# A change to a kernel

A Trainium2 kernel in raw Bass. Each change is traced through the code before it is run; then its result is given, and at the end why.

## The inputs

The reference program's inputs, by name, type and shape:

~~~text
x: float32 [32, 128, 128]
ctx_1024: float32 [32, 128, 128]
mask_BxS2_if1: int32 [32, 128]
mask_BxS2_ik1: int32 [32, 128]
L0_xattn_W0: float32 [128, 128]
L0_xattn_W1: float32 [128, 128]
L0_ffn_router_w: float32 [8, 128]
L0_ffn_w1: float32 [8, 512, 128]
L0_ffn_b1: float32 [8, 512]
L0_ffn_w2: float32 [8, 128, 512]
L0_ffn_b2: float32 [8, 128]
L1_xattn_Wq: float32 [128, 128]
L1_xattn_bq: float32 [128]
L1_xattn_Wk: float32 [128, 128]
L1_xattn_bk: float32 [128]
L1_xattn_Wv: float32 [128, 128]
L1_xattn_bv: float32 [128]
L1_xattn_Wp: float32 [128, 128]
L1_xattn_bp: float32 [128]
L1_ffn_router_w: float32 [8, 128]
L1_ffn_router_b: float32 [8]
L1_ffn_W: float32 [8, 128, 256]
L1_ffn_V: float32 [8, 128, 256]
L1_ffn_W_out: float32 [8, 256, 128]
L2_xattn_ln1_w: float32 [128]
L2_xattn_ln1_b: float32 [128]
L2_xattn_ln2_w: float32 [128]
L2_xattn_ln2_b: float32 [128]
L2_xattn_Wq: float32 [128, 1024]
L2_xattn_Wkv: float32 [128, 2048]
L2_xattn_Wo: float32 [1024, 128]
L2_ffn_gate_w: float32 [128, 8]
L2_ffn_gate_up_w: float32 [8, 128, 512]
L2_ffn_down_w: float32 [8, 256, 128]
L3_xattn_Wq_w: float32 [128, 128]
L3_xattn_Wq_b: float32 [128]
L3_xattn_Wk_w: float32 [128, 128]
L3_xattn_Wk_b: float32 [128]
L3_ffn_gate_w: float32 [128, 8]
L3_ffn_w1: float32 [8, 128, 512]
L3_ffn_b1: float32 [8, 512]
L3_ffn_w2: float32 [8, 512, 128]
L3_ffn_b2: float32 [8, 128]
~~~

## The kernel

This version passes the check below. Parts that the changes do not touch are left out, as marked.

~~~python
from contextlib import ExitStack
import concourse.bass as bass
from concourse import mybir
import numpy as np
ALU = mybir.AluOpType
ACT = mybir.ActivationFunctionType
AX = mybir.AxisListType
F32 = mybir.dt.float32
BF16 = mybir.dt.bfloat16
I32 = mybir.dt.int32
U32 = mybir.dt.uint32
F32R = mybir.dt.float32r
P = 128
B = 32
G = 4
NG = B // G
E = 8
H1 = 512
EPS = 1e-5
# ... lines 20 to 39 left out
class Steps:
    def __init__(self, counter, names):
        self.base, self.names = counter.value, names
        self.counter, self.seen = counter, 0
    def tick(self, name):
        assert self.names[self.seen % len(self.names)] == name, (name, self.names[self.seen % len(self.names)])
        self.seen += 1
        return 1
    def at(self, turn, name):
        return turn * len(self.names) + (self.base + self.names.index(name) + 1)
    def close(self, turns):
        assert self.names == [] or (self.seen and self.seen % len(self.names) == 0), (self.seen, len(self.names))
        self.counter.value = self.base + turns * len(self.names)
class Chain:
    def __init__(self, eng):
        self.eng = eng
    def link(self, ins=None):
        self.eng.drain()
class Counter:
    def __init__(self, sem):
        self.sem, self.value = sem, 0
# ... lines 61 to 71 left out
def build(nc, A, out):
    with ExitStack() as top:
        names = set()
        def sb_in(ctx, name, shape, dt=F32):
            while name in names:
                name += "_"
            names.add(name)
            return ctx.enter_context(nc.sbuf_tensor(name, shape, dt))
        def sb(name, shape, dt=F32):
            return sb_in(top, name, shape, dt)
        def counter(name):
            return Counter(top.enter_context(nc.semaphore(name)))
        ps = top.enter_context(nc.psum_tensor("psum_banks", [P, 8, 512], F32))
        bank = [ps[:, i, :] for i in range(8)]
        X = sb("x_rows", [P, B, P])
        PAIRED = sb("paired_rows", [P, 2 * B * P])
        XN = PAIRED[:, 0:B * P].rearrange("p (t d) -> p t d", d=P)
        Y1 = PAIRED[:, B * P:2 * B * P].rearrange("p (t d) -> p t d", d=P)
        YY = PAIRED[:, :].rearrange("p (t k d) -> p t k d", k=2, d=P)
# ... lines 91 to 112 left out
        WT = sb("mix_weights", [P, 2, B])
# ... lines 114 to 120 left out
        ctx_rstd = sb("ctx_rstd", [P, B])
# ... lines 122 to 143 left out
        dve_done = counter("dve_done")
# ... lines 145 to 172 left out
        pairs_staged = counter("pairs_staged")
        pairs_combined = counter("pairs_combined")
        latents_normed = counter("latents_normed")
        context_normed = counter("context_normed")
# ... lines 177 to 182 stand in the diff
        tail_kept = counter("tail_kept")
        logits_made = counter("logits_made")
        logits_read = counter("logits_read")
        y_turned = counter("y_turned")
# ... lines 187 to 189 left out
        def group(t, g):
            return t[:, bass.ds(g * G, G), :]
        def flat(ap):
            return ap.rearrange("p a d -> p (a d)")
# ... lines 194 to 202 left out
        with ExitStack() as ph:
            block = ph.enter_context(nc.Block())
            @block.sync
            def _(sp):
                sp.dma_start(mask_i, A["mask_BxS2_if1"]).then_inc(mask_words.sem, 16)
                for w in range(W):
                    sp.dma_start(group(X, w), group_rows("x", 0, w)).then_inc(x_loaded[w].sem, 16)
# ... lines 210 to 213 left out
            def _(pool):
                for c in stream_counters:
                    pool.drain().then_inc(c[3].sem, 1)
# ... lines 217 to 239 left out
            def _(dve):
                for c in stream_counters:
                    dve.drain().then_inc(c[2].sem, 1)
                dve.memset(ones[:, :], 1.0)
                dve.memset(braw[:, :], 0.0).then_inc(dve_done.sem, 1)
                dve.wait_ge(mask_words.sem, 16)
                dve.tensor_scalar(mask_b, mask_i, 0.0, MASKED, ALU.is_equal, ALU.mult).then_inc(mask_made.sem, 1)
            @block.tensor
            def _(pe):
                for c in stream_counters:
                    pe.drain().then_inc(c[0].sem, 1)
            @block.scalar
            def _(act):
                for c in stream_counters:
                    act.drain().then_inc(c[1].sem, 1)
# ... lines 255 to 258 left out
        dve_done.value, pool_done.value = 1, 4
# ... lines 260 to 262 left out
        def load_the_rest(sp, bsp, mbf, mraw):
            def load(dst, src, by_element=False, c=loaded):
                sp.dma_start(dst, src, allow_slow_non_contiguous=by_element).then_inc(c.sem, 16)
                c.value += 16
            for w in range(W):
# ... lines 268 to 270 left out
                sp.dma_start(group(X, W + w), group_rows("x", 1, w)).then_inc(x_loaded[w].sem, 16)
# ... lines 272 to 300 left out
            bias_stored.value = 16 * (3 * (len(BIAS_PARTS) + 1) + 1)
            sp.wait_ge(bias_stored.sem, bias_stored.value)
            sp.dma_start(rows3[:, :], bias_dram[:, :]).then_inc(rows_loaded.sem, 16)
            sp.wait_ge(loaded.sem, loaded.value)
# ... lines 305 to 314 stand in the diff
        def refine_scales(ch, dve, rstd, work):
            half, sq = work[:, 0, :], work[:, 1, :]
            ch.link(dve.tensor_tensor(sq, rstd, rstd, ALU.mult))
# ... lines 318 to 324 stand in the diff
            for w in range(W):
                if here:
                    here(w)
                for j in range(G):
                    dve.bn_stats(st["stats"][:, w * G + j, :], src(w)(j))
            ch.link()
            for j in range(W * G):
                dve.bn_aggr(st["mv"][:, j, :], st["stats"][:, j, :])
# ... lines 333 to 339 left out
                    ins = dve.tensor_scalar(dst(w)(j), src(w)(j), st["mv"][:, n, 0:1], st["rstd"][:, n:n + 1],
                                            ALU.subtract, ALU.mult)
# ... lines 342 to 354 left out
        def combine(dve, ch, g, layer):
            slots = CHOICES[layer]
            for k in range(slots):
                for j in range(G):
                    t = g * G + j
                    xt = flat(X[:, bass.ds(t, 1), :])
# ... lines 361 to 363 left out
        def x_tile(g):
            return lambda j: flat(X[:, bass.ds(g * G + j, 1), :])
# ... lines 366 to 374 left out
        def tail_norms(dve, ch, i, SS, st, T, free=None):
# ... lines 376 to 418 left out
        def carve(big, at, shape):
            n = int(np.prod(shape[1:]))
            v = big[:, at:at + n]
            return v.rearrange("p (a b) -> p a b", b=shape[2]) if len(shape) == 3 else v
# ... lines 423 to 426 left out
        def attention_0():
            with ExitStack() as ph:
# ... lines 429 to 451 left out
                def _(pool):
# ... lines 453 to 455 left out
                    def body(w, i, S, t, more):
# ... lines 457 to 462 left out
                        pool.tensor_tensor(flat(t["xu"][:, :, :]), flat(t["u"][:, :, :]), flat(group(X, g)), ALU.add).then_inc(S.pool.sem, S.POOL.tick("x_and_u"))
# ... lines 464 to 467 left out
                    pool.tensor_scalar(mbf[:, 1, :], mraw[:, 1, :], 0.0, MASKED, ALU.is_equal, ALU.mult).then_inc(masks_split_made.sem, 1)
                    pool.tensor_copy(bsp[:, 0, :], braw[:, :]).then_inc(bias_split_made.sem, 1)
                    pool.drain()
                    pool.tensor_tensor(bres[:, 0, :], braw[:, :], bsp[:, 0, :], ALU.subtract)
                    pool.drain()
                    pool.tensor_copy(bsp[:, 1, :], bres[:, 0, :]).then_inc(bias_split_made.sem, 1)
                    pool.drain()
                    pool.tensor_tensor(bres[:, 1, :], bres[:, 0, :], bsp[:, 1, :], ALU.subtract)
                    pool.drain()
# ... lines 477 to 518 left out
                def _(act):
                    def body(w, i, S, t):
# ... lines 521 to 528 left out
                        for h in range(2):
# ... lines 530 to 538 left out
                            act.copy(flat(t["probsT"]), B_[:, :]).then_inc(S.act.sem, S.ACT.tick(f"p_turned{h}"))
# ... lines 540 to 544 left out
                def _(dve):
                    ch = Chain(dve)
                    def body(w, i, S, t):
                        g, A_ = i * W + w, t["A"]
                        for h in range(2):
                            dve.wait_ge(S.pe.sem, S.PE.at(i, f"scores{h}"))
                            dve.tensor_reduce(t["nmax"][:, h, :], A_[:, :].rearrange("p (j l) -> p j l", j=G), AX.X, ALU.max, negate=True).then_inc(S.dve.sem, S.DVE.tick(f"max{h}"))
# ... lines 552 to 558 left out
                            for j in range(G):
                                dst, add = (t["u"][:, j, :], t["u"][:, j, :]) if h == 0 else (x_tile(g)(j), t["xu"][:, j, :])
# ... lines 561 to 586 left out
        def route(layer, top, capacity):
            n_tiles = {0: TILES_TOP2, 1: TILES_CAP, 2: TILES_TOP2, 3: TILES_TOP1}[layer]
            with ExitStack() as ph:
# ... lines 590 to 597 left out
                keep = sb_in(ph, "kept", [P, 2, B])
# ... lines 599 to 629 left out
                def _(pool):
                    def eight(i, s, first):
                        pool.wait_ge(tiles_marked.sem, i + (marked0 + 1))
                        pool.tensor_tensor(hot_tile[:, s, :, :], hot_tile[:, s, :, :].bitcast(F32),
                                           pair_row[:, :, :].rearrange("p b k -> p (b k)")[:, bass.ds(i * EIGHT, EIGHT)].unsqueeze(2).to_broadcast([P, EIGHT, n_tiles]),
                                           ALU.mult).then_inc(pairs_made.sem, 1)
# ... lines 636 to 638 left out
                def _(dve):
# ... lines 640 to 652 left out
                    if top == 2:
                        dve.tensor_tensor(ohb[:, :, :], oh[:, 0, :, :], oh[:, 1, :, :], ALU.add).then_inc(dve_done.sem, 1)
# ... lines 655 to 732 left out
                def _(act):
# ... lines 734 to 738 left out
                    if layer == 0:
                        for i in range(TURNED):
# ... lines 741 to 746 left out
                            else:
                                n, step = 256 if i == 17 else 512, HB if i < 8 else 512
                                dst = (SETA1, SETA2, flat(wsmall[:, 2:8, :]))[i // 8]
                                act.copy(dst[:, (i % 8) * step:(i % 8) * step + n], bank[2 + i % 6][:, 0:n]).then_inc(act_done.sem, 1)
                    if layer == 1:
                        for i in range(MADE):
# ... lines 753 to 756 left out
                            else:
                                k = i - 6
                                dst = (wqk if k < 4 else wvo)[:, :, :].rearrange("p (q i r) d -> p q i r d", q=2, r=2)[:, k % 4 // 2, :, k % 2, :]
# ... lines 760 to 813 left out
        def experts(layer):
# ... lines 815 to 825 left out
            with ExitStack() as ph:
                xr = sb_in(ph, "tile_rows", [P, SLOTS, P])
                xt = sb_in(ph, "tile_turned", [P, 2, P])
# ... lines 829 to 956 left out
                def _(dve):
                    if weights_here:
                        dve.wait_ge(weights_here.sem, weights_here.value)
                    if layer == 3:
                        dve.tensor_copy(W1[:, :].rearrange("p (e f) -> p e f", f=HB)[:, :, H1:HB], late_b1[:, :].rearrange("p (e c) -> p e c", e=E))
                        dve.drain()
                    if not gated:
                        dve.wait_ge(b2_loaded.sem, b2_here)
                    def step(k, u):
                        j, s = k - 1, (u - 1) % SLOTS
                        if not gated and exists(j):
# ... lines 968 to 970 left out
                            dve.tensor_tensor(yo[:, s, :], bank[6 + s % 2][:, 0:P], b2[:, bass.ds(off, P)], ALU.add).then_inc(expert_kept.sem, 1)
                        j, s = k + 2, (u + 2) % SLOTS
                        if exists(j):
# ... lines 974 to 976 left out
                            dve.tensor_copy(xt[:, s % 2, :], bank[s % 2][:, 0:P]).then_inc(rows_turned_kept.sem, 1)
                            if not fixed:
                                dve.tensor_copy(w1[:, s % 4, :], W1[:, bass.ds(off, WIDE)]).then_inc(weights_placed.sem, 1)
                        j, s = k + 1, (u + 1) % 2
                        if gated and exists(j):
                            dve.wait_ge(gates_kept.sem, j + (gates_kept.value + 1))
                            dve.wait_ge(hidden_made.sem, j * PARTS + (hidden_made.value + 2))
                            dve.tensor_tensor(hidT[:, s, :], hidden_bank(s, 1)[:, 0:2 * P], gat[:, s, :], ALU.mult).then_inc(hidden_kept.sem, 1)
# ... lines 985 to 1007 left out
        def gather_group(pool, g, top):
            for t in range(g * G, (g + 1) * G):
                for k in range(top):
                    dst = (XN, Y1)[k]
                    pool.indirect_dma_start(dst[:, t, :], None, ys[0:TILES_TOP2 * P, :], bass.IndirectOffsetOnAxis(ap=POS[:, k, t:t + 1], axis=0)).then_inc(gathered[g % 2].sem, 16)
        def group_is_here(pool, g, top):
            pool.wait_ge(gathered[g % 2].sem, gathered[g % 2].value + 16 * G * top * (g // 2 + 1))
            pool.sem_inc(rows_here.sem, 1)
# ... lines 1016 to 1019 left out
        def load_pairs(sp, layer):
            top = CHOICES[layer]
            dst = YY if top == 2 else XN
            src = ys[0:top * B * P, :].rearrange("(t p k) d -> p t k d", p=P, k=2) if top == 2 else ys[0:B * P, :].rearrange("(t p) d -> p t d", p=P)
            for i in range(TURNS):
                for w in range(W):
# ... lines 1026 to 1028 left out
                    sp.dma_start(dst[:, at], src[:, at]).then_inc(pairs_here[w].sem, 16)
# ... lines 1030 to 1035 left out
        def load_expert_weights(sp, layer):
# ... lines 1037 to 1048 left out
            for dst, src in srcs:
                sp.dma_start(dst, src).then_inc(done.sem, 16)
            done.value += 16 * len(srcs)
        def combine_and_store(layer):
            with nc.Block() as block:
# ... lines 1054 to 1062 left out
                def _(dve):
                    ch = Chain(dve)
                    with dve.Fori(0, TURNS) as i:
                        for w in range(W):
# ... lines 1067 to 1071 left out
                            dve.sem_inc(combined.sem, 1)
                @block.sync
                def _(sp):
                    with sp.Fori(0, NG) as g:
                        sp.wait_ge(combined.sem, g + 1)
                        sp.dma_start(out[bass.ds(g * G, G), :, :].rearrange("t p d -> p t d"), group(X, g)).then_inc(stored.sem, 16)
                    sp.wait_ge(stored.sem, 16 * NG)
# ... lines 1079 to 1088 left out
        def attention_1(layer_before):
            with ExitStack() as ph:
# ... lines 1091 to 1128 left out
                def _(dve):
# ... lines 1130 to 1134 left out
                    def soft_heads(i, S, t, src, name, at):
                        dst, red = t[name], t["red"]
                        dve.wait_ge(S.pe.sem, S.PE.at(i, name))
                        ch.link(dve.tensor_reduce(red[:, at, :], heads(src), AX.X, ALU.max))
                        dve.tensor_tensor(heads(dst), heads(src), wide(red[:, at, :]), ALU.subtract).then_inc(S.dve.sem, S.DVE.tick(f"{name}_less"))
# ... lines 1140 to 1143 left out
                        dve.tensor_tensor(heads(dst), heads(dst), wide(red[:, at + 1, :]), ALU.mult).then_inc(S.dve.sem, S.DVE.tick(f"{name}_soft"))
                        yield
                    def body(w, i, S, t):
# ... lines 1147 to 1150 left out
                        dve.tensor_tensor(t["kvm"][:, :, P:VX], B_[:, 0:G].unsqueeze(2).to_broadcast([P, G, 16]),
                                          blocks[:, P:VX].unsqueeze(1).to_broadcast([P, G, 16]), ALU.mult).then_inc(S.dve.sem, S.DVE.tick("kv_masked"))
# ... lines 1153 to 1157 left out
                        dve.tensor_tensor(o, o, t["q"], ALU.add).then_inc(S.dve.sem, S.DVE.tick("o"))
# ... lines 1159 to 1174 left out
                def _(act):
                    def body(w, i, S, t):
                        g, A_, B_ = i * W + w, t["A"], t["B"]
                        def keep(step, name, dst):
                            act.wait_ge(S.pe.sem, S.PE.at(i, step))
                            act.copy(flat(t[dst][:, :, :]), B_[:, :]).then_inc(S.act.sem, S.ACT.tick(name))
# ... lines 1181 to 1250 left out
        def attention_2(layer_before):
            assert layer_before in SCATTERED
            with ExitStack() as ph:
# ... lines 1254 to 1256 left out
                probs = carve(flat(XN[:, :, :]), 0, [P, 2 * 4, 256]).rearrange("p (s h) k -> p s h k", s=2)
                probsT = [sb_in(ph, f"probs_turned_{n}", [P, 2, 2, 512], F32R) for n in ("hi", "lo")]
                queries = [sb_in(ph, f"queries_{n}", [P, 4, P], F32R) for n in ("hi", "lo")]
                mixed = carve(flat(XN[:, :, :]), 2048, [P, 2 * 4, P]).rearrange("p (s h) q -> p s h q", s=2)
                nmax = sb_in(ph, "neg_max2", [P, 2, 4])
                sums = sb_in(ph, "sums2", [P, 2, 4])
                rinv = sb_in(ph, "rinv2", [P, 2, 4])
                staged = sb_in(ph, "staged_pairs", [P, G, 2, P])
                latents = sb_in(ph, "latents_normed", [P, G, P])
# ... lines 1266 to 1273 stand in the diff
                FIRST, LAST = -3, UNITS + 1
                STEPS = LAST - FIRST + 1
# ... lines 1276 to 1282 stand in the diff
                @block.sync
                def _(sp):
                    pair_rows = ys[0:2 * B * P, :].rearrange("(t p k) d -> p t k d", p=P, k=2)
                    normed = xn.rearrange("(t p) d -> p t d", p=P)
                    def stage(n):
                        if n:
                            sp.wait_ge(pairs_combined.sem, n)
                        sp.dma_start(staged[:, :, :, :], pair_rows[:, n * G:(n + 1) * G]).then_inc(pairs_staged.sem, 16)
                    def store(n):
                        sp.wait_ge(tail_ready.sem, n + 1)
                        sp.dma_start(normed[:, n * G:(n + 1) * G, :], tail[:, :, :]).then_inc(tail_stored.sem, 16)
                        sp.wait_ge(tail_stored.sem, 16 * (n + 1))
# ... lines 1295 to 1297 left out
                    sp.dma_start(flat(Y1[:, 0:16, :]).rearrange("p (c d) -> p c d", d=P), A["L2_ffn_down_w"].rearrange("e (c p) d -> p (e c) d", p=P)).then_inc(weights_a.sem, 16)
# ... lines 1299 to 1307 left out
                def norm_there(i):
                    return not isinstance(i, int) or 0 <= i < NG - 1
                def tail_there(i):
                    return not isinstance(i, int) or 1 <= i < NG
                def signal(eng, S, sem, name, ins):
                    (ins or eng.drain()).then_inc(sem.sem, S.tick(name))
# ... lines 1314 to 1325 left out
                def place(i, c):
                    b = i * G + c // 4
                    return b, c // 4 % 2, c % 4, i * CYCLE + c
                @block.gpsimd
                def _(pool):
                    def copy(b, s):
                        y = flat(KVT[:, bass.ds(b, 1), :])
                        pool.tensor_copy(yparts[:, 2 * s, :], y)
                        pool.tensor_copy(flat(ycopy[:, :, :]), y)
                        pool.drain()
# ... lines 1336 to 1345 stand in the diff
                        if there(m + 1):
                            p = (u + 1) % 2
# ... lines 1348 to 1365 stand in the diff
                    b2, u2 = batch_unit(b, u, 2)
                    b3, u3 = batch_unit(b, u, 3)
                    b0, u0 = batch_unit(b, u, -2)
                    s2, s1 = (s + (u + 2) // 4) % 2, (s + (u - 1) // 4) % 2
                    def turn_probs(c):
                        if not there(m):
                            return None
                        for h in range(4):
                            ins = pe.transpose(bank[T_BANK][:, h * P:(h + 1) * P], probs[:, par, h, c * P:(c + 1) * P], ident[:, :])
                        return ins
                    if isinstance(m, int) and m == FIRST:
                        pe.wait_ge(dve_done.sem, D.base)
                    else:
                        pe.wait_ge(dve_done.sem, at(D, m - 1, "probs_lo_1"))
# ... lines 1380 to 1383 left out
                    if there(m + 2):
                        if u2 == 0:
                            pe.wait_ge(pool_done.sem, b2 + (pool_done.value + 1))
                        for h in range(4):
                            for k, (q, y) in enumerate(PARTS):
                                ins = pe.matmul(bank[S_BANKS[par] + h // 2][:, (h % 2) * 256:(h % 2 + 1) * 256], queries[q][:, h, :], yparts[:, 2 * s2 + y, :],
                                                start=(k == 0), stop=(k == 2))
                    signal(pe, PEs, pe_done, "scores", ins)
                    if u == 2 and there(m + 2):
                        if not (isinstance(b, int) and b < 1):
                            pe.wait_ge(y_added.sem, b + y_added.value)
# ... lines 1395 to 1402 stand in the diff
                        pe.wait_ge(logits_read.sem, i)
                    ins = None
                    if there(m + 3):
                        for h in range(4):
                            ins = pe.matmul(bank[Q_BANK][:, h * P:(h + 1) * P], wqk[:, 4 * u3 + h, :], flat(KVT[:, bass.ds(b3, 1), P:2 * P]), start=True, stop=True)
                    signal(pe, PEs, pe_done, "queries", ins)
                    if there(m):
                        pe.wait_ge(dve_done.sem, at(D, m, "probs_lo_0"))
                    signal(pe, PEs, pe_done, "probs_turned_1", turn_probs(1))
                    ins = None
                    if there(m - 1):
                        pe.wait_ge(dve_done.sem, at(D, m - 1, "mixed_kept"))
# ... lines 1415 to 1422 left out
                    if there(m - 2):
                        pe.wait_ge(dve_done.sem, at(D, m - 1, "mixed_kept"))
                        if u0 == 0 and not (isinstance(b0, int) and b0 == 0):
                            pe.wait_ge(y_added.sem, b0 + y_added.value)
                        for h in range(4):
# ... lines 1428 to 1439 stand in the diff
                        pe.wait_ge(tail_ready.sem, i)
                        turn_group(pe, bank[Q_BANK], tile_in(tail)).then_inc(tail_turned_made.sem, 1)
                    if c == 12 and tail_there(i):
# ... lines 1443 to 1447 left out
                def keep_turned(act, n, bank_, src, dst, at_):
                    act.wait_ge(src.sem, n + 1)
                    act.activation(KVT[:, bass.ds(n * G, G), dst:dst + P], bank[bank_][:, :].rearrange("p (j d) -> p j d", d=P), ACT.Identity,
                                   scale=cols[:, at_:at_ + 1], bias=cols[:, at_ + 1:at_ + 2]).then_inc(turned_kept.sem, 1)
# ... lines 1452 to 1454 left out
                def act_step(act, i, c):
                    b, s, u, m = place(i, c)
                    par = u % 2
                    def keep(n, made, bank_, dst, name):
                        ins = None
                        if there(n):
# ... lines 1461 to 1473 stand in the diff
                    keep(m + 3, "queries", Q_BANK, flat(queries[0][:, :, :]), "queries_hi")
                    keep(m, "probs_turned_1", T_BANK, probsT[0][:, par, 1, :], "probs_hi_1")
                    ins = None
                    if there(m + 2):
                        act.wait_ge(dve_done.sem, at(D, m, "max"))
                        for h in range(4):
                            ins = act.activation(probs[:, par, h, :], bank[S_BANKS[par] + h // 2][:, (h % 2) * 256:(h % 2 + 1) * 256], ACT.Exp,
                                                 bias=nmax[:, par, h:h + 1], accum_out=sums[:, par, h:h + 1])
                    signal(act, ACs, act_done, "exp", ins)
                def add_rows(dve, b, m):
# ... lines 1484 to 1553 stand in the diff
                    def keep_rest(n, hi_made, bank_, hi, lo, name):
                        ins = None
                        if there(n):
                            dve.wait_ge(act_done.sem, at(ACs, m, hi_made))
                            ins = dve.tensor_tensor(lo, bank[bank_][:, :], hi.bitcast(F32), ALU.subtract)
# ... lines 1559 to 1575 stand in the diff
                        ins = dve.tensor_reduce(nmax[:, par, :], ps[:, S_BANKS[par]:S_BANKS[par] + 2, :].rearrange("p r (h k) -> p (r h) k", k=256), AX.X, ALU.max, negate=True)
                    signal(dve, D, dve_done, "max", ins)
                    if u == 2 and there(m + 2):
                        dve.wait_ge(y_hi.sem, b + (y_hi.value + 2))
                        dve.tensor_tensor(yrows[:, 2 * (1 - s) + 1, :], bank[Y_BANK][:, 0:2 * P], yrows[:, 2 * (1 - s), :].bitcast(F32), ALU.subtract).then_inc(y_kept.sem, 1)
                    keep_rest(m + 3, "queries_hi", Q_BANK, flat(queries[0][:, :, :]), flat(queries[1][:, :, :]), "queries_lo")
                    keep_rest(m, "probs_hi_1", T_BANK, probsT[0][:, par, 1, :], probsT[1][:, par, 1, :], "probs_lo_1")
                    ins = None
                    if there(m - 1):
# ... lines 1585 to 1590 stand in the diff
                    turn_group(pe, bank[Q_BANK], tile_in(context)).then_inc(context_turned.sem, 1)
                    pe.wait_ge(latents_normed.sem, 1)
                    turn_group(pe, bank[Z_BANK], tile_in(latents)).then_inc(latents_turned.sem, 1)
                    pe.wait_ge(turned_kept.sem, 2)
                    all_steps(pe_step)(pe)
                    pe.wait_ge(tail_ready.sem, NG)
                    turn_group(pe, bank[Q_BANK], tile_in(tail)).then_inc(tail_turned_made.sem, 1)
                    pe.wait_ge(tail_kept.sem, NG)
                    tail_logits(pe)
                @block.scalar
                def _(act):
                    keep_turned(act, 0, Q_BANK, context_turned, 0, 2)
                    keep_turned(act, 0, Z_BANK, latents_turned, P, 4)
                    all_steps(act_step)(act)
                    keep_tail(act, NG - 1)
# ... lines 1606 to 1617 stand in the diff
                for c in (pool_done, y_turned, y_hi, y_kept, y_added):
                    c.value += B
                weights_a.value += 16
        def attention_3(layer_before):
            SCALE = float(P) ** -0.5
            with ExitStack() as ph:
# ... lines 1624 to 1678 left out
                def _(act):
                    def body(w, i, S, t):
# ... lines 1681 to 1696 left out
                        act.copy(flat(t["probsT"]), B_[:, :]).then_inc(S.act.sem, S.ACT.tick("p_turned"))
# ... lines 1698 to 1702 left out
                def _(dve):
                    ch = Chain(dve)
                    def body(w, i, S, t):
# ... lines 1706 to 1708 left out
                        dve.tensor_scalar(t["nmax"][:, :], t["nmax"][:, :], SCALE, None, ALU.mult).then_inc(S.dve.sem, S.DVE.tick("max"))
# ... lines 1710 to 1714 left out
                        for j in range(G):
                            xt = x_tile(g)(j)
# ... lines 1717 to 1757 left out
~~~

## The check

Each version is built for the chip and then run in the instruction-level simulator with its race detector on. The run must end, and the outputs must be finite and agree with the reference within bounds. A version can fail by a data race, a semaphore race, a deadlock, NaN or inf, wrong values, a read of memory that it has not written, or a refusal by the build. The simulator fills memory that was never written with NaN and refuses most reads of bytes that still belong to an earlier tile.

## Change 1, to the kernel above

~~~diff
--- before.py
+++ after.py
@@ -177,6 +177,7 @@
         latents_turned = counter("latents_turned")
         context_turned = counter("context_turned")
         turned_kept = counter("turned_kept")
+        scales_made = counter("scales_made")
         tail_ready = counter("tail_ready")
         tail_stored = counter("tail_stored")
         tail_turned_made = counter("tail_turned_made")
@@ -305,10 +306,9 @@
         rows_loaded.value, weights_b.value = 16, 32
         R_SMALL = 0
         R_ROUTER = R_SMALL + 4 * P
-        def seed_scales(ch, dve, var, rstd, work, factor=1.0, term=EPS):
+        def seed_scales(ch, dve, rstd, work):
             half, sq = work[:, 0, :], work[:, 1, :]
             bits = work[:, 2, :].bitcast(I32)
-            ch.link(dve.tensor_scalar(sq, var, factor, term, ALU.mult, ALU.add))
             dve.tensor_scalar(half, sq, -0.5, None, ALU.mult)
             ch.link(dve.tensor_scalar(bits, sq.bitcast(I32), 1, None, ALU.logical_shift_right))
             ch.link(dve.tensor_scalar(rstd.bitcast(I32), bits, -1.0, RSQRT_SEED, ALU.mult, ALU.add))
@@ -318,7 +318,8 @@
             ch.link(dve.tensor_tensor(sq, sq, half, ALU.mult))
             ch.link(dve.scalar_tensor_tensor(rstd, sq, 1.5, rstd, ALU.add, ALU.mult))
         def norm_scales(ch, dve, var, rstd, work):
-            seed_scales(ch, dve, var, rstd, work)
+            ch.link(dve.tensor_scalar(work[:, 1, :], var, EPS, None, ALU.add))
+            seed_scales(ch, dve, rstd, work)
             for _ in range(3):
                 refine_scales(ch, dve, rstd, work)
         def norm_all(dve, ch, st, src, dst, signal, free=None, here=None):
@@ -1266,8 +1267,10 @@
                 context = sb_in(ph, "context_normed", [P, G, P])
                 tail = sb_in(ph, "tail_rows2", [P, G, P])
                 tail_turned = sb_in(ph, "tail_turned2", [P, G, P])
-                n_stats, n_mv, n_rstd, n_work = (sb_in(ph, f"latent_{n}", sh) for n, sh in (("stats", [P, G, 6]), ("mv", [P, G, 2]), ("rstd", [P, G]), ("work", [P, 3, G])))
-                t_stats, t_mv, t_rstd, t_work = (sb_in(ph, f"tail2_{n}", sh) for n, sh in (("stats", [P, G, 6]), ("mv", [P, G, 2]), ("rstd", [P, G]), ("work", [P, 3, G])))
+                row_stats_, row_mv, row_rstd, row_work = (sb_in(ph, f"rows2_{n}", sh) for n, sh in (("stats", [P, 2, G, 6]), ("mv", [P, 2 * G, 2]), ("rstd", [P, 2 * G]), ("work", [P, 3, 2 * G])))
+                scale_of = sb_in(ph, "scale_of_rows", [P, 2, B])
+                group_scale = sb_in(ph, "group_scale", [P, 3, G])
+                weighted = carve(flat(Y1[:, :, :]), 16 * P, [P, G, P])
                 lg, mx, ix = sb_in(ph, "lg2", [P, G, E]), sb_in(ph, "mx2", [P, G, E]), sb_in(ph, "ix2", [P, G, E], U32)
                 UNITS = 4 * B
                 CYCLE = 16
@@ -1276,7 +1279,7 @@
                 S_BANKS, T_BANK, Z_BANK, Q_BANK, Y_BANK = (0, 2), 4, 5, 6, 7
                 PEs = Steps(pe_done, ["probs_turned_0", "scores", "queries", "probs_turned_1", "mixed", "out"])
                 ACs = Steps(act_done, ["probs_hi_0", "queries_hi", "probs_hi_1", "exp"])
-                D = Steps(dve_done, ["inverse", "probs_lo_0", "max", "queries_lo", "probs_lo_1", "mixed_kept"])
+                D = Steps(dve_done, ["probs_lo_0", "inverse", "max", "queries_lo", "probs_lo_1", "mixed_kept"])
                 SCALED = Steps(probs_scaled, ["scaled"])
                 PARTS = ((0, 0), (0, 1), (1, 0))
                 block = ph.enter_context(nc.Block())
@@ -1336,10 +1339,50 @@
                         pool.tensor_tensor(yparts[:, 2 * s + 1, :], y, yparts[:, 2 * s, :].bitcast(F32), ALU.subtract).then_inc(pool_done.sem, 1)
                     def norm_context(n):
                         at_ = bass.ds(n * G, G)
+                        pool.tensor_copy(group_scale[:, 0, :], ctx_rstd[:, at_])
+                        pool.drain()
                         pool.tensor_tensor(context[:, :, :], CT[:, at_, :], ctx_mv[:, at_, 0:1].to_broadcast([P, G, P]), ALU.subtract)
                         pool.drain()
-                        ins = pool.tensor_tensor(context[:, :, :], context[:, :, :], ctx_rstd[:, at_].unsqueeze(2).to_broadcast([P, G, P]), ALU.mult)
+                        ins = pool.tensor_tensor(context[:, :, :], context[:, :, :], group_scale[:, 0, :].unsqueeze(2).to_broadcast([P, G, P]), ALU.mult)
                         ins.then_inc(context_normed.sem, 1)
+                    def add_pairs(n, k):
+                        at_ = bass.ds(n * G, G)
+                        pool.tensor_copy(group_scale[:, 1, :], WT[:, k, at_])
+                        pool.drain()
+                        pool.tensor_tensor(weighted[:, :, :], staged[:, :, k, :], group_scale[:, 1, :].unsqueeze(2).to_broadcast([P, G, P]), ALU.mult)
+                        pool.drain()
+                        return pool.tensor_tensor(X[:, at_, :], X[:, at_, :], weighted[:, :, :], ALU.add)
+                    def scale_rows(n, half, dst):
+                        at_, own = bass.ds(n * G, G), slice(half * G, (half + 1) * G)
+                        pool.tensor_copy(group_scale[:, 2, :], scale_of[:, half, at_])
+                        pool.drain()
+                        pool.tensor_tensor(dst[:, :, :], X[:, at_, :], row_mv[:, own, 0:1].to_broadcast([P, G, P]), ALU.subtract)
+                        pool.drain()
+                        return pool.tensor_tensor(dst[:, :, :], dst[:, :, :], group_scale[:, 2, :].unsqueeze(2).to_broadcast([P, G, P]), ALU.mult)
+                    def norm_part(n, c):
+                        if c in (1, 2):
+                            if c == 1:
+                                pool.wait_ge(pairs_staged.sem, n * 16 + 16)
+                            ins = add_pairs(n, c - 1)
+                            if c == 2:
+                                ins.then_inc(pairs_combined.sem, 1)
+                            else:
+                                pool.drain()
+                        if c == 5:
+                            if not (isinstance(n, int) and n == 0):
+                                pool.wait_ge(context_turned.sem, n)
+                            norm_context(n)
+                        if c == 9:
+                            pool.wait_ge(scales_made.sem, n + 1)
+                            if not (isinstance(n, int) and n == 0):
+                                pool.wait_ge(latents_turned.sem, n)
+                            scale_rows(n, 0, latents).then_inc(latents_normed.sem, 1)
+                    def tail_part(n, c):
+                        if c == 10:
+                            pool.wait_ge(scales_made.sem, n + 3)
+                            if isinstance(n, int) and n >= NG - 2:
+                                pool.wait_ge(tail_stored.sem, 16 * n)
+                            scale_rows(n, 1, tail).then_inc(tail_ready.sem, 1)
                     def step(eng, i, c):
                         b, s, u, m = place(i, c)
                         ins = None
@@ -1348,18 +1391,21 @@
                             pool.wait_ge(dve_done.sem, at(D, m, "inverse"))
                             ins = pool.tensor_tensor(probs[:, p, :, :], probs[:, p, :, :], rinv[:, p, :].unsqueeze(2).to_broadcast([P, 4, 256]), ALU.mult)
                         signal(pool, SCALED, probs_scaled, "scaled", ins)
-                        if c == 1 and norm_there(i):
-                            pool.wait_ge(context_turned.sem, i + 1)
-                            norm_context(i + 1)
+                        if norm_there(i):
+                            norm_part(i + 1, c)
+                        if tail_there(i):
+                            tail_part(i - 1, c)
                         if u == 0 and there(m) and not (isinstance(b, int) and b + 1 >= B):
                             pool.wait_ge(y_turned.sem, b + (y_turned.value + 1))
                             if c == 12:
                                 pool.wait_ge(turned_kept.sem, i * 2 + 4)
                             copy(b + 1, 1 - s)
-                    norm_context(0)
+                    for c in range(10):
+                        norm_part(0, c)
                     pool.wait_ge(turned_kept.sem, 2)
                     copy(0, 0)
                     all_steps(step)(pool)
+                    tail_part(NG - 1, 10)
                 def pe_step(pe, i, c):
                     b, s, u, m = place(i, c)
                     par = u % 2
@@ -1395,8 +1441,8 @@
                         for k in range(2):
                             ins = pe.transpose(bank[Y_BANK][:, k * P:(k + 1) * P], ycopy[:, k, :], ident[:, :])
                         ins.then_inc(y_turned.sem, 1)
-                    if c in (3, 7) and norm_there(i):
-                        pe.wait_ge(turned_kept.sem, i * 2 + (3 if c == 3 else 4))
+                    if c in (7, 11) and norm_there(i):
+                        pe.wait_ge(turned_kept.sem, i * 2 + (3 if c == 7 else 4))
                     if c == 12 and tail_there(i):
                         pe.wait_ge(tail_kept.sem, i)
                     if c == 13 and tail_there(i):
@@ -1428,12 +1474,12 @@
                             ins = pe.matmul(bank[Y_BANK][:, 0:P], mixed[:, par, h, :], wvo[:, 4 * u0 + h, :], start=(u0 == 0 and h == 0), stop=(u0 == 3 and h == 3),
                                             skip_group_check=True)
                     signal(pe, PEs, pe_done, "out", ins)
-                    if (c in (2, 6) and norm_there(i)) or (c in (11, 12) and tail_there(i)):
+                    if (c in (6, 10) and norm_there(i)) or (c in (11, 12) and tail_there(i)):
                         pe.wait_ge(dve_done.sem, at(D, m, "queries_lo"))
-                    if c == 2 and norm_there(i):
+                    if c == 6 and norm_there(i):
                         pe.wait_ge(context_normed.sem, i + 2)
                         turn_group(pe, bank[Q_BANK], tile_in(context)).then_inc(context_turned.sem, 1)
-                    if c == 6 and norm_there(i):
+                    if c == 10 and norm_there(i):
                         pe.wait_ge(latents_normed.sem, i + 2)
                         turn_group(pe, bank[Q_BANK], tile_in(latents)).then_inc(latents_turned.sem, 1)
                     if c == 11 and tail_there(i):
@@ -1461,13 +1507,13 @@
                             act.wait_ge(pe_done.sem, at(PEs, m, made))
                             ins = act.copy(dst, bank[bank_][:, :])
                         signal(act, ACs, act_done, name, ins)
-                    if c == 3 and norm_there(i):
+                    keep(m, "probs_turned_0", T_BANK, probsT[0][:, par, 0, :], "probs_hi_0")
+                    if c == 7 and norm_there(i):
                         keep_turned(act, i + 1, Q_BANK, context_turned, 0, 2)
-                    if c == 7 and norm_there(i):
+                    if c == 11 and norm_there(i):
                         keep_turned(act, i + 1, Q_BANK, latents_turned, P, 4)
                     if c == 12 and tail_there(i):
                         keep_tail(act, i - 1)
-                    keep(m, "probs_turned_0", T_BANK, probsT[0][:, par, 0, :], "probs_hi_0")
                     if u == 2 and there(m + 2):
                         act.wait_ge(y_turned.sem, b + (y_turned.value + 2))
                         act.copy(yrows[:, 2 * (1 - s), :], bank[Y_BANK][:, 0:2 * P]).then_inc(y_hi.sem, 1)
@@ -1484,70 +1530,63 @@
                     dve.wait_ge(pe_done.sem, at(PEs, m - 1, "out"))
                     xt = flat(X[:, bass.ds(b - 1, 1), :])
                     dve.tensor_tensor(xt, xt, bank[Y_BANK][:, 0:P], ALU.add).then_inc(y_added.sem, 1)
-                def add_pairs(dve, ch, n, tiles):
-                    for k in range(2):
-                        for j in tiles:
-                            xt = flat(X[:, bass.ds(n * G + j, 1), :])
-                            ins = dve.scalar_tensor_tensor(xt, staged[:, j, k, :], WT[:, k, bass.ds(n * G + j, 1)], xt, ALU.mult, ALU.add)
-                        ch.link(ins)
-                def row_stats(dve, ch, n, stats):
+                def row_stats(dve, ch, n, half):
                     for j in range(G):
-                        ins = dve.bn_stats(stats[:, j, :], x_tile(n)(j))
+                        ins = dve.bn_stats(row_stats_[:, half, j, :], x_tile(n)(j))
                     ch.link(ins)
-                def seed(dve, ch, stats, mv, rstd, work, factor, term):
-                    for j in range(G):
-                        dve.bn_aggr(mv[:, j, :], stats[:, j, :])
+                def aggregate(dve, ch, halves):
+                    for half in halves:
+                        for j in range(G):
+                            dve.bn_aggr(row_mv[:, half * G + j, :], row_stats_[:, half, j, :])
                     ch.link()
-                    seed_scales(ch, dve, mv[:, :, 1], rstd[:, :], work, factor, term)
-                def normed_rows(dve, n, mv, rstd, dst):
-                    for j in range(G):
-                        ins = dve.tensor_scalar(dst[:, j, :], x_tile(n)(j), mv[:, j, 0:1], rstd[:, j:j + 1], ALU.subtract, ALU.mult)
-                    return ins
-                def norm_part(dve, ch, n, c):
-                    if c in (0, 1):
-                        if c == 0:
-                            dve.wait_ge(pairs_staged.sem, n * 16 + 16)
-                        add_pairs(dve, ch, n, (2 * c, 2 * c + 1))
-                        if c == 1:
-                            dve.sem_inc(pairs_combined.sem, 1)
-                    if c == 2:
-                        row_stats(dve, ch, n, n_stats)
-                    if c == 3:
-                        seed(dve, ch, n_stats, n_mv, n_rstd, n_work, 1.0 + EPS, EPS * EPS)
-                    if c in (4, 5):
-                        for _ in range(6 - c):
-                            refine_scales(ch, dve, n_rstd[:, :], n_work)
-                    if c == 6:
-                        if not (isinstance(n, int) and n == 0):
-                            dve.wait_ge(latents_turned.sem, n)
-                        normed_rows(dve, n, n_mv, n_rstd, latents).then_inc(latents_normed.sem, 1)
+                def seed(dve, ch):
+                    sq, var = row_work[:, 1, :], row_mv[:, :, 1]
+                    dve.tensor_scalar(sq[:, 0:G], var[:, 0:G], 1.0 + EPS, EPS * EPS, ALU.mult, ALU.add)
+                    ch.link(dve.tensor_scalar(sq[:, G:2 * G], var[:, G:2 * G], EPS, None, ALU.add))
+                    seed_scales(ch, dve, row_rstd[:, :], row_work)
+                def refine(dve, ch, n):
+                    for _ in range(n):
+                        refine_scales(ch, dve, row_rstd[:, :], row_work)
+                def keep_scales(dve, ch, *groups):
+                    for half, n in enumerate(groups):
+                        if n is not None:
+                            dve.tensor_copy(scale_of[:, half, bass.ds(n * G, G)], row_rstd[:, half * G:(half + 1) * G])
+                    ch.link()
+                    dve.sem_inc(scales_made.sem, 1)
                 def tail_part(dve, ch, n, c):
-                    if c == 7:
-                        row_stats(dve, ch, n, t_stats)
-                    if c == 8:
-                        seed(dve, ch, t_stats, t_mv, t_rstd, t_work, 1.0, EPS)
-                    if c in (9, 10):
-                        for _ in range(11 - c):
-                            refine_scales(ch, dve, t_rstd[:, :], t_work)
-                    if c == 11:
-                        if isinstance(n, int) and n >= NG - 2:
-                            dve.wait_ge(tail_stored.sem, 16 * n)
-                        normed_rows(dve, n, t_mv, t_rstd, tail).then_inc(tail_ready.sem, 1)
-                    if c == 13:
+                    if c == 12:
                         dve.wait_ge(logits_made.sem, n + 1)
                         ch.link(dve.tensor_copy(flat(lg[:, :, :]), bank[Q_BANK][:, 0:G * E]))
                         dve.sem_inc(logits_read.sem, 1)
                         for j in range(G):
                             ins = dve.max(mx[:, j, :], lg[:, j, :])
                         ch.link(ins)
-                    if c == 14:
+                    if c == 13:
                         for j in range(G):
                             ins = dve.max_index(ix[:, j, :], mx[:, j, :], lg[:, j, :])
                         ch.link(ins)
-                    if c == 15:
+                    if c == 14:
                         dve.tensor_copy(flat(group(MX, n)), flat(mx[:, :, :]))
                         dve.tensor_copy(flat(group(LG, n)), flat(lg[:, :, :]))
                         ch.link(dve.tensor_copy(flat(group(IX, n)), flat(ix[:, :, :])))
+                def side_work(dve, ch, i, c):
+                    if c == 3 and norm_there(i):
+                        dve.wait_ge(pairs_combined.sem, i + 2)
+                        row_stats(dve, ch, i + 1, 0)
+                    if c == 4 and tail_there(i):
+                        row_stats(dve, ch, i - 1, 1)
+                    if norm_there(i) or tail_there(i):
+                        if c == 5:
+                            aggregate(dve, ch, [h for h, there_ in ((0, norm_there(i)), (1, tail_there(i))) if there_])
+                        if c == 6:
+                            seed(dve, ch)
+                        if c == 7:
+                            refine(dve, ch, 1)
+                        if c == 8:
+                            refine(dve, ch, 2)
+                            keep_scales(dve, ch, i + 1 if norm_there(i) else None, i - 1 if tail_there(i) else None)
+                    if tail_there(i):
+                        tail_part(dve, ch, i - 1, c)
                 def dve_step(dve, ch, i, c):
                     b, s, u, m = place(i, c)
                     par = u % 2
@@ -1559,17 +1598,13 @@
                         signal(dve, D, dve_done, name, ins)
                     if u == 2 and there(m - 3):
                         add_rows(dve, b, m)
+                    keep_rest(m, "probs_hi_0", T_BANK, probsT[0][:, par, 0, :], probsT[1][:, par, 0, :], "probs_lo_0")
                     ins = None
                     if there(m + 1):
                         p = (u + 1) % 2
                         dve.wait_ge(act_done.sem, at(ACs, m - 1, "exp"))
                         ins = dve.reciprocal(rinv[:, p, :], sums[:, p, :])
                     signal(dve, D, dve_done, "inverse", ins)
-                    if norm_there(i):
-                        norm_part(dve, ch, i + 1, c)
-                    if tail_there(i):
-                        tail_part(dve, ch, i - 1, c)
-                    keep_rest(m, "probs_hi_0", T_BANK, probsT[0][:, par, 0, :], probsT[1][:, par, 0, :], "probs_lo_0")
                     ins = None
                     if there(m + 2):
                         dve.wait_ge(pe_done.sem, at(PEs, m, "scores"))
@@ -1585,6 +1620,7 @@
                         dve.wait_ge(pe_done.sem, at(PEs, m, "mixed"))
                         ins = dve.tensor_copy(flat(mixed[:, (u + 1) % 2, :, :]), bank[Z_BANK][:, :])
                     signal(dve, D, dve_done, "mixed_kept", ins)
+                    side_work(dve, ch, i, c)
                 @block.tensor
                 def _(pe):
                     pe.wait_ge(context_normed.sem, 1)
@@ -1606,12 +1642,22 @@
                 @block.vector
                 def _(dve):
                     ch = Chain(dve)
-                    for c in range(7):
-                        norm_part(dve, ch, 0, c)
+                    ch.link(dve.memset(row_mv[:, :, :], 1.0))
+                    dve.wait_ge(pairs_combined.sem, 1)
+                    row_stats(dve, ch, 0, 0)
+                    aggregate(dve, ch, [0])
+                    seed(dve, ch)
+                    refine(dve, ch, 3)
+                    keep_scales(dve, ch, 0, None)
                     all_steps(lambda eng, i, c: dve_step(eng, ch, i, c))(dve)
                     add_rows(dve, B, LAST + 1)
                     ch.link()
-                    for c in range(7, CYCLE):
+                    row_stats(dve, ch, NG - 1, 1)
+                    aggregate(dve, ch, [1])
+                    seed(dve, ch)
+                    refine(dve, ch, 3)
+                    keep_scales(dve, ch, None, NG - 1)
+                    for c in range(12, 15):
                         tail_part(dve, ch, NG - 1, c)
                 for c in (PEs, ACs, D, SCALED):
                     c.close(STEPS)
~~~

### Trace

1. The hunks in order:
- Counter `scales_made` is added.
- `seed_scales` loses `var`, `factor` and `term`. `norm_scales` now writes `work[:, 1, :]` = var + EPS first.
- The separate latent/tail stats become `row_stats_`, `row_mv`, `row_rstd`, `row_work` with two halves. `scale_of`, `group_scale` and `weighted` (in Y1) are new.
- `D` puts "probs_lo_0" before "inverse".
- Pool takes over pair addition (c 1, 2), latents (c 9) and tail (c 10), and its context moves from c 1 to c 5.
- PE's context and latent turns move from c 2/6 to 6/10, and their waits from 3/7 to 7/11.
- ACT's `keep("probs_turned_0")` moves ahead of `keep_turned`/`keep_tail`, now at c 7, 11, 12.
- DVE gets `side_work` at the end of a step; logits move from c 13-15 to 12-14.
- The DVE prologue and epilogue are rewritten.

2. Scale arithmetic. Old latents used factor 1+EPS and term EPS². Old tail used 1 and EPS. New `seed` writes `sq[:, 0:G]` with `1.0 + EPS, EPS * EPS` and `sq[:, G:2*G]` with `EPS, None, ALU.add`. A drain follows before `half` reads `sq`. The refinement count was 2+1; it is now 1+2, and 3 at both ends. The values agree. Is any half uninitialised at the first seed? Half 1 of `row_mv` has no aggregate until turn 1, but `ch.link(dve.memset(row_mv[:, :, :], 1.0))` writes it, and both halves of `sq` are written. Nothing unwritten is read.

3. `scales_made` by hand. The prologue gives 1. Turn i (0..7) adds one at c 8, since norm or tail exists in each, giving i+2. Pool c 9 with n=i+1 waits for n+1 = i+2. Pool c 10 with n=i-1 waits for n+3 = i+2. The epilogue gives 10, and `tail_part(NG - 1, 10)` waits for 7+3 = 10. Turns -1 and 8 satisfy neither predicate. There is one incrementer, behind a drain.

4. `pairs_combined`. Pool `norm_part(0, 2)` gives 1, and DVE's prologue waits for 1. Turn i's c 2 gives i+2, and DVE c 3 waits for i+2. The increment rides on the last X addition. Staged k=1 is read by the multiply, which is drained before that addition, so SP's `stage(n)` cannot overwrite it early. `pairs_staged` is awaited at n*16+16, and each stage is issued after the prior one's consumer.

5. Pool hazards inside the helpers. In `add_pairs`, copy to `group_scale[:,1]`, drain, multiply into `weighted`, drain, add into X; after k=0 `else: pool.drain()` follows. The next X reader on Pool is c 9, after the c 5 drains. In `scale_rows` the scale copy and both arithmetic ops are separated by drains. All work stays in the same partitions, so the warning about Pool instructions crossing Q7 cores does not bite, and the drains stand there too. No operand is in PSUM, which Pool may not touch. The broadcast shapes are [P,G,P] from [P,G,1], the form already used with `ctx_mv`.

6. Who else touches `weighted`? It is Y1 columns 2048..2559. The printed weight DMA fills `Y1[:, 0:16, :]`, columns 0..2047; probs and mixed lie in XN at 0..3071. Is there a user of Y1 tiles 16..19 in lines 1254-1256 or 1299-1307? Those lines are left out. The printed counter updates at the phase end add only 16 to `weights_a`, which matches the single printed load. `weighted` is written before each read.

7. Does the tail row read complete rows? Row statistics for i-1 moved from c 7 to c 4. The last row of group i-1 is batch 4i-1, added by `add_rows` at c 2 of turn i. At turn 7 no c 3 side work supplies a drain between them. The path is: the addition increments `y_added`; PE at step 2 has u0==0 and waits `y_added` for b0; PE then finishes "out"(2) and "mixed"(3); DVE waits for "mixed"(3) before side work of step 4. The same-engine read-after-write is covered by semaphores. The last group has `add_rows`, then `ch.link()`.

8. Reuse of the row buffers across engines.
- `row_mv` half 0 is read by Pool at c 9 and rewritten at c 5 next turn; half 1 is read at c 10. DVE's later "probs_lo_0" depends, through PE's turning of scaled probs, on later Pool steps. The wait on `probs_scaled` itself is in left-out lines near 1380.
- `scale_of` has separate columns per group.
- `context` rewrite at c 5 waits `context_turned` n; `latents` waits `latents_turned` n.
- `tail` rewrite in turn i needs store(i-2). SP's loop is left out, but the staging wait that preceded tail writes on DVE in the same turn (c 0 before c 11) now precedes them on Pool (c 1 before c 10), so the inherited order moves with the writer. Groups 6 and 7 keep an explicit `tail_stored` wait. PE's read of the old tail is fifteen steps back in the chain.

9. Could the new "inverse" position form a cycle? "probs_lo_0"(m) needs ACT hi_0(m), PE turned_0(m), and unit m's scaling, done at Pool step m-1 from "inverse"(m-1). "inverse"(m) needs exp(m-1). Every edge goes backwards. The ticks run probs_lo_0, inverse, max, queries_lo, probs_lo_1, mixed_kept, matching `D`. `rinv[p]` is rewritten two steps later, after PE consumed scaled(m+1). `sums` is rewritten by exp only after "max", which now still follows "inverse".

10. Q_BANK. PE step 6 waits "queries_lo"(6), turns context; ACT 7 keeps it; PE 7 waits turned_kept 2i+3 before queries. ACT's earlier hi_0(7) needs only turned_0(7), which PE issues before that wait. Latents: PE 10, ACT 11, value 2i+4, also awaited by Pool at c 12 before the copy of the next group's first batch. Step 11 end turns the tail, ACT 12 keeps it, and PE 12 waits `tail_kept` i. Step 12 end makes logits; DVE reads them at the end of its step 12. PE reaches them needing only "mixed_kept"(11) and "queries_lo"(12), so no cycle arises. PE 13 waits `logits_read` i before overwriting. Same-bank accesses by different engines, which the Trainium skill's "PSUM — Partial Sum Buffer" page calls a hardware error, are kept apart.

11. Pool-side blocking. PE 6 end needs Pool 5, PE 10 end needs Pool 9, PE 11 end needs Pool 10; each Pool step needs DVE "inverse" of its own step at most. Pool 9 needs DVE side work 8, and DVE 3 needs Pool 2. Start: Pool passes c 1, 2, 5 without DVE and meets c 9 at scales_made 1; DVE needs only pairs_combined 1. End: Pool's tail 7 waits for 10, then PE, ACT and DVE c 12-14 follow. It terminates.

12. Space: old small buffers 96 words, new 96, plus 64+12 words, 304 bytes. The total cannot be formed, and the growth is small. The shown callers of `seed_scales` are `norm_scales` and `seed`, and both are adapted.

13. Weighing: no fault was followed to a failure. The riskiest new access is Pool's tail read of X and DVE's c 4 statistics, closed by the `y_added` wait in PE's "out" part and the drained `sem_inc(scales_made.sem, 1)`. The residual doubt is the Y1 region behind left-out lines. The forecast is a pass.

Verdict before the run: it passes the check (chance of passing: 82 in 100).

### Result

The version failed with a data race.

~~~text
RaceCondition: Single-core race (core 0)
WRITE(group_scale) without proper synchronization with prior op READ(group_scale) which is Pool instruction #322, but this WRITE is only synchronized with Pool instructions through #321.
Prior Instruction I-6711 :  PL TensorTensor out=[dt.float32@latents_normed_set:[[512, 128], [1, 512]]] in=[dt.float32@latents_normed_set:[[512, 128], [1, 512]], dt.float32@group_scale_set+8:[[12, 128], [1, 4], [0, 128]]] op=AluOpType.mult  update:S[latents_normed]++1
Current Instruction I-6721 :  PL TensorCopy out=[dt.float32@group_scale_set+8:[[12, 128], [1, 4]]] in=[dt.float32@scale_of_rows_set:R[Pool_tmp_6730][[64, 128], [1, 4]]] 
~~~

## Why change 1 failed

Another version passed the same check. Against the failing version:

~~~diff
--- before.py
+++ after.py
@@ -1269,7 +1269,7 @@
                 tail_turned = sb_in(ph, "tail_turned2", [P, G, P])
                 row_stats_, row_mv, row_rstd, row_work = (sb_in(ph, f"rows2_{n}", sh) for n, sh in (("stats", [P, 2, G, 6]), ("mv", [P, 2 * G, 2]), ("rstd", [P, 2 * G]), ("work", [P, 3, 2 * G])))
                 scale_of = sb_in(ph, "scale_of_rows", [P, 2, B])
-                group_scale = sb_in(ph, "group_scale", [P, 3, G])
+                group_scale = sb_in(ph, "group_scale", [P, 5, G])
                 weighted = carve(flat(Y1[:, :, :]), 16 * P, [P, G, P])
                 lg, mx, ix = sb_in(ph, "lg2", [P, G, E]), sb_in(ph, "mx2", [P, G, E]), sb_in(ph, "ix2", [P, G, E], U32)
                 UNITS = 4 * B
@@ -1347,18 +1347,18 @@
                         ins.then_inc(context_normed.sem, 1)
                     def add_pairs(n, k):
                         at_ = bass.ds(n * G, G)
-                        pool.tensor_copy(group_scale[:, 1, :], WT[:, k, at_])
+                        pool.tensor_copy(group_scale[:, 1 + k, :], WT[:, k, at_])
                         pool.drain()
-                        pool.tensor_tensor(weighted[:, :, :], staged[:, :, k, :], group_scale[:, 1, :].unsqueeze(2).to_broadcast([P, G, P]), ALU.mult)
+                        pool.tensor_tensor(weighted[:, :, :], staged[:, :, k, :], group_scale[:, 1 + k, :].unsqueeze(2).to_broadcast([P, G, P]), ALU.mult)
                         pool.drain()
                         return pool.tensor_tensor(X[:, at_, :], X[:, at_, :], weighted[:, :, :], ALU.add)
                     def scale_rows(n, half, dst):
                         at_, own = bass.ds(n * G, G), slice(half * G, (half + 1) * G)
-                        pool.tensor_copy(group_scale[:, 2, :], scale_of[:, half, at_])
+                        pool.tensor_copy(group_scale[:, 3 + half, :], scale_of[:, half, at_])
                         pool.drain()
                         pool.tensor_tensor(dst[:, :, :], X[:, at_, :], row_mv[:, own, 0:1].to_broadcast([P, G, P]), ALU.subtract)
                         pool.drain()
-                        return pool.tensor_tensor(dst[:, :, :], dst[:, :, :], group_scale[:, 2, :].unsqueeze(2).to_broadcast([P, G, P]), ALU.mult)
+                        return pool.tensor_tensor(dst[:, :, :], dst[:, :, :], group_scale[:, 3 + half, :].unsqueeze(2).to_broadcast([P, G, P]), ALU.mult)
                     def norm_part(n, c):
                         if c in (1, 2):
                             if c == 1:
~~~

`scale_rows` serves both halves through one slot, `group_scale[:, 2, :]`. Columns start at 2*G = 8, which is the message's `group_scale_set+8`.

In turns 1 to 6, c 9 runs `scale_rows(n, 0, latents).then_inc(latents_normed.sem, 1)`. Its last instruction is I-6711, the multiply that reads the slot, and no drain follows. At c 10 Pool issues the scaling of `probs`, also without a drain. Then `tail_part` calls `scale_rows(n, 1, tail)`, whose first instruction, I-6721, copies `scale_of[:, 1, at_]` into the same slot. The copy's drain comes after it. `copy(b + 1, 1 - s)`, which has a drain, runs only at u == 0. The `scales_made` value awaited at c 10 is the one c 9 already awaited, so it adds no order. Hence "only synchronized with Pool instructions through #321".

The deciding rule is the message's: a Pool write must be synchronised with an earlier Pool read.

The repair's `3 + half` and `[P, 5, G]` separate the addresses. The `1 + k` lines do not bear on this pair; `add_pairs` already drains after its slot's reader.

All operands start at partition 0. The GPSIMD page says a core starts instruction N+1 after finishing its share of N, so each core reads its scales before overwriting them. By that rule a chip is unharmed and the edit only satisfies the checker (chip not run).

On a chip. Only the checker objects to this; by the code and the pages no harm to the result on a chip follows (not run).

The trace in hindsight. The forecast was wrong. Step 5 went wrong: "In `scale_rows` the scale copy and both arithmetic ops are separated by drains." That holds inside one call, but the boundary between calls was never tested. Its remark that the same partitions keep the hazard away fits the chip, but was assumed to satisfy the race detector as well.

Step 8 examined reuse of `row_mv`, `scale_of`, `context`, `latents` and `tail`, and omitted `group_scale`, the one scratch that both calls share.

The printed lines showed it. `return pool.tensor_tensor(...)` ends `scale_rows` undrained. The c 9 branch adds only `.then_inc`. At c 9, u is 1, so `copy` with its drain is skipped, and the next write to the slot is the first line of `scale_rows` at c 10. By contrast, `add_pairs` has a drain between its slot's reader and its return, and c 1 adds `pool.drain()`. Step 13 therefore ranked X and the statistics as riskiest when a shared slot was open.

To carry over. When a helper with scratch is called from adjacent pipeline steps on one engine, follow its last undrained read to the next call's first write, and judge that pair separately for the race detector and for the chip.
